# A change to a kernel

A Trainium2 kernel in Tile. Each change is traced through the code before it is run; then its result is given, and at the end why.

## The inputs

From the reference program:

~~~python
kernel_name = 'mk_adj_preln_d2_adj_256_1b63d0'
def setup_inputs(seed: int = 0):
    np.random.seed(seed)
    _w = jnp.asarray
    def _rec_inputs():
        import jax
        import jax.numpy as jnp
        _gk = jax.random.key(seed)
        x = -0.000929 + 1 * jax.random.normal(jax.random.fold_in(_gk, 1), (16, 1024, 256), jnp.float32)
        _w = (1.0 + jnp.arange(1024, dtype=jnp.float32)) ** -0.5
        _w = _w / _w.mean()
        _pij = jnp.clip(0.03125 * _w[:, None] * _w[None, :], 0.0, 1.0)
        _a = jax.random.uniform(jax.random.fold_in(_gk, 2), (16, 1024, 1024)) < _pij
        adj = _a.astype(jnp.int32)
        return x, adj
    x, adj = _rec_inputs()
    def _L0_gnn_setup():
        import jax, jax.numpy as jnp
        import numpy as np
        B, N, E, H = (2, 2048, 256, 4)
        DK = E // H
        key = jax.random.key(seed)
        ks = jax.random.split(key, 7)
        xav = lambda k, shape, fan_in, fan_out: jax.random.uniform(k, shape, minval=-1.0, maxval=1.0, dtype=jnp.float32) * np.sqrt(6.0 / (fan_in + fan_out))
        return {'node_embeddings': jax.random.normal(ks[0], (B, N, E), dtype=jnp.float32), 'adjacency_matrices': jax.random.randint(ks[1], (B, N, N), 0, 2, dtype=jnp.int32), 'Wq': xav(ks[2], (H, E, DK), E, DK), 'Wk': xav(ks[3], (H, E, DK), E, DK), 'Wv': xav(ks[4], (H, E, DK), E, DK), 'Wo': xav(ks[5], (E, E), E, E), 'bo': jnp.zeros((E,), dtype=jnp.float32)}
    _L0_gnn_all = _L0_gnn_setup()
    _L0_gnn_in = {k: v for k, v in _L0_gnn_all.items() if k in ('Wq', 'Wk', 'Wv', 'Wo', 'bo', )}
    del _L0_gnn_all
    def _L1_gnn_setup():
        import math
        import jax, jax.numpy as jnp
        import numpy as np
        B, N, E, H = (1, 4096, 256, 8)
        D = E // H
        key = jax.random.key(seed)
        ks = jax.random.split(key, 10)
        s = 1.0 / math.sqrt(E)
        return {'x': jax.random.normal(ks[0], (B, N, E), dtype=jnp.float32), 'adjacency': jax.random.randint(ks[1], (B, N, N), 0, 2, dtype=jnp.int32), 'Wq': jax.random.normal(ks[2], (E, E), dtype=jnp.float32) * s, 'bq': jnp.zeros((E,), dtype=jnp.float32), 'Wk': jax.random.normal(ks[3], (E, E), dtype=jnp.float32) * s, 'bk': jnp.zeros((E,), dtype=jnp.float32), 'Wv': jax.random.normal(ks[4], (E, E), dtype=jnp.float32) * s, 'bv': jnp.zeros((E,), dtype=jnp.float32), 'Wo': jax.random.normal(ks[5], (E, E), dtype=jnp.float32) * s, 'bo': jnp.zeros((E,), dtype=jnp.float32)}
    _L1_gnn_all = _L1_gnn_setup()
    _L1_gnn_in = {k: v for k, v in _L1_gnn_all.items() if k in ('Wq', 'bq', 'Wk', 'bk', 'Wv', 'bv', 'Wo', 'bo', )}
    del _L1_gnn_all
    return {
        "x": x,
        "adj": adj,
        "L0_gnn_Wq": _L0_gnn_in["Wq"],
        "L0_gnn_Wk": _L0_gnn_in["Wk"],
        "L0_gnn_Wv": _L0_gnn_in["Wv"],
        "L0_gnn_Wo": _L0_gnn_in["Wo"],
        "L0_gnn_bo": _L0_gnn_in["bo"],
        "L1_gnn_Wq": _L1_gnn_in["Wq"],
        "L1_gnn_bq": _L1_gnn_in["bq"],
        "L1_gnn_Wk": _L1_gnn_in["Wk"],
        "L1_gnn_bk": _L1_gnn_in["bk"],
        "L1_gnn_Wv": _L1_gnn_in["Wv"],
        "L1_gnn_bv": _L1_gnn_in["bv"],
        "L1_gnn_Wo": _L1_gnn_in["Wo"],
        "L1_gnn_bo": _L1_gnn_in["bo"],
    }
~~~

## The kernel

This version passes the check below.

~~~python
import math
from contextlib import ExitStack
import concourse.bass as bass
import concourse.tile as tile
from concourse import mybir
from concourse.bass import ts
from concourse.masks import make_identity
from concourse._compat import with_exitstack
F32 = mybir.dt.float32
BF16 = mybir.dt.bfloat16
I32 = mybir.dt.int32
F8 = mybir.dt.float8e4
AF = mybir.ActivationFunctionType
ALU = mybir.AluOpType
PSUM = bass.MemoryType.PSUM
P = 128
EPS = 1e-5
HEADS = (4, 8)
LEAD = 2
LARGE = ("k", "q", "values", "end_half")
COUNTS = ("count", "count_added")
SUM_MIN, SUM_MAX = 1e-15, 1e15
BIG = 1e20
MASKED = 1e30
MIN_INIT = 1e28
class Weights:
    pass
def load_weights(nc, const, a):
    w, loads = Weights(), []
    def mat(src, name):
        t = const.tile([P, 2, 256], F32, tag=name, name=name)
        loads.append((t, src.rearrange("(c p) f -> p c f", p=P)))
        return t
    def row(src, name):
        t = const.tile([P, 256], F32, tag=name, name=name)
        loads.append((t, src.partition_broadcast(P)))
        return t
    def col(src, name):
        t = const.tile([P, 2], F32, tag=name, name=name)
        loads.append((t, src.rearrange("(c p) -> p c", p=P)))
        return t
    w.k, w.q, w.v, w.o = [], [], [], []
    def mats(layer):
        for kind, of in (("k", w.k), ("q", w.q), ("v", w.v), ("o", w.o)):
            of.append(mat(a[f"w{kind}{layer}"], f"w{kind}{layer}"))
    mats(0)
    w.bo = [row(a["bo0"], "bo0"), row(a["bo1"], "bo1")]
    w.bq = col(a["bq1"], "bq1")
    w.bk = col(a["bk1"], "bk1")
    w.bv = col(a["bv1"], "bv1")
    mats(1)
    w.ident = const.tile([P, P], F32, tag="ident", name="ident")
    make_identity(nc, w.ident)
    w.ones = const.tile([P, 64], F32, tag="ones", name="ones")
    nc.gpsimd.memset(w.ones, 1.0)
    w.mhalf = const.tile([P, 4], F32, tag="mhalf", name="mhalf")
    nc.gpsimd.memset(w.mhalf, -0.5)
    return w, loads
def fast_program(ctx, tc, a, w, loads, chk):
    nc = tc.nc
    x, adj, out = a["x"], a["adj"], a["out"]
    B, N, E = x.shape
    NT = N // P
    QH = N // 512
    xp = ctx.enter_context(tc.tile_pool(name="xp", bufs=3))
    adjp = ctx.enter_context(tc.tile_pool(name="adjp", bufs=1))
    actp = ctx.enter_context(tc.tile_pool(name="actp", bufs=2))
    work = ctx.enter_context(tc.tile_pool(name="work", bufs=2))
    pp = ctx.enter_context(tc.tile_pool(name="pp", bufs=2))
    small = ctx.enter_context(tc.tile_pool(name="small", bufs=2))
    ps_s = ctx.enter_context(tc.tile_pool(name="ps_s", bufs=3, space=PSUM))
    ps_o = ctx.enter_context(tc.tile_pool(name="ps_o", bufs=1, space=PSUM))
    dram = ctx.enter_context(
        tc.tile_pool(name="dram", bufs=4, space=bass.MemoryType.DRAM)
    )
    nc.vector.memset(chk, 1.0)
    nc.scalar.activation(chk, chk, AF.Identity)
    def psum_pair(name):
        return ps_s.tile([P, 2, 512], F32, tag="ps_s", name=name)
    xs = {}
    def open_x(b, half):
        t = xp.tile([P, 4, E], F32, tag=f"x{half}", name=f"x_{b}_{half}")
        nc.sync.dma_start(t, x[b, ts(half, 512), :].rearrange("(t p) e -> p t e", p=P))
        xs[b, half] = t
    class Mask:
        def __init__(self, b):
            self.b, self.src, self.flipped, self.m = b, {}, {}, {}
        def load(self, t, at=None):
            if at is None:
                at = adjp.tile([P, N], BF16, tag="adj", name=f"adj_{self.b}_{t}")
            self.src[t] = at
            nc.gpsimd.dma_start(at, adj[self.b, ts(t, P), :])
        def flip(self, t, to=None):
            if to is None:
                to = adjp.tile([P, NT, P], BF16, tag="adjT", name=f"adjT_{self.b}_{t}")
            self.flipped[t] = to
            nc.sync.dma_start_transpose(to, self.src.pop(t))
        def put(self, t):
            qh = t // 4
            if t % 4 == 0:
                self.m[qh] = actp.tile(
                    [P, NT, 512], F8, tag="mask", bufs=5, name=f"mask_{self.b}_{qh}"
                )
            nc.scalar.activation(
                self.m[qh][:, :, ts(t % 4, P)], self.flipped.pop(t), AF.Identity,
                bias=w.mhalf[:, 0:1], saturate=False,
            )
        def second(self, u):
            m = self.m[u // 4][:, ts(u % 4, 2), :]
            nc.vector.tensor_scalar(
                m, m, -0.5, 0.5, op0=ALU.not_equal, op1=ALU.subtract, saturate=False
            )
    class Inputs:
        def __init__(self, b, layer):
            self.b, self.layer, self.n = b, layer, f"{b}_{layer}"
            self.hn, self.hT, self.mv, self.rstd, self.shift = {}, {}, {}, {}, {}
            self.qT = {}
        def stats(self, half, tiles=range(4)):
            n = f"{self.n}_{half}"
            if 0 in tiles:
                self.mv[half] = small.tile([P, 4, 2], F32, tag="mv", name=f"mv_{n}")
            mv = self.mv[half]
            for i in tiles:
                stats = small.tile(
                    [P, nc.vector.BN_STATS_DIM], F32, tag="stats", name=f"st_{n}_{i}"
                )
                nc.vector.bn_stats(stats, xs[self.b, half][:, i, :])
                nc.vector.bn_aggr(mv[:, i, :], stats)
            if 3 in tiles:
                ve = small.tile([P, 4], F32, tag="ve", name=f"ve_{n}")
                nc.vector.tensor_scalar_add(ve, mv[:, :, 1], EPS)
                self.rstd[half] = small.tile([P, 4], F32, tag="rstd", bufs=4, name=f"rstd_{n}")
                nc.gpsimd.tensor_tensor(self.rstd[half], ve, w.mhalf, ALU.pow)
                less = small.tile([P, 4], F32, tag="less", name=f"less_{n}")
                nc.vector.tensor_scalar_mul(less, mv[:, :, 0], -1.0)
                self.shift[half] = small.tile([P, 4], F32, tag="shift", bufs=4, name=f"shift_{n}")
                nc.gpsimd.tensor_mul(self.shift[half], less, self.rstd[half])
        def norm(self, half, tiles=range(4)):
            n = f"{self.n}_{half}"
            if 0 in tiles:
                self.hn[half] = work.tile([P, 4, E], F32, tag="hn", bufs=1, name=f"hn_{n}")
            for i in tiles:
                nc.scalar.activation(
                    self.hn[half][:, i, :], xs[self.b, half][:, i, :], AF.Relu,
                    bias=self.shift[half][:, i : i + 1], scale=self.rstd[half][:, i : i + 1],
                )
        def add_bias(self, half):
            rows = xs[self.b, half]
            nc.gpsimd.dma_start(
                rows, w.bo[self.layer].unsqueeze(1).to_broadcast([P, 4, E]), accum_op=ALU.add
            )
        def turn(self, half):
            hn = self.hn.pop(half)
            self.hT[half] = actp.tile([P, 2, 512], F32, tag="hT", name=f"hT_{self.n}_{half}")
            pt = psum_pair(f"ph_{self.n}_{half}")
            for c in range(2):
                for i in range(4):
                    nc.tensor.transpose(pt[:, c, ts(i, P)], hn[:, i, ts(c, P)], w.ident)
            nc.scalar.copy(self.hT[half], pt)
        def kq(self, half, is_q):
            if half == 0 and not is_q:
                self.kT = actp.tile([P, 2, N], F32, tag="kT", name=f"kT_{self.n}")
                self.v = actp.tile([P, NT, E], F32, tag="v", name=f"v_{self.n}")
            if is_q:
                to = self.qT[half] = actp.tile(
                    [P, 2, 512], F32, tag="qT", bufs=3, name=f"qT_{self.n}_{half}"
                )
            else:
                to = self.kT[:, :, ts(half, 512)]
            wt = w.q if is_q else w.k
            pq = psum_pair(f"pq_{self.n}_{half}_{int(is_q)}")
            for m in range(2):
                for c in range(2):
                    nc.tensor.matmul(
                        pq[:, m, :], wt[self.layer][:, c, ts(m, P)], self.hT[half][:, c, :],
                        start=(c == 0), stop=(c == 1),
                    )
            if self.layer == 0:
                if is_q:
                    nc.vector.tensor_copy(to, pq)
                else:
                    nc.scalar.copy(to, pq)
            else:
                for m in range(2):
                    if is_q:
                        nc.vector.tensor_scalar_add(to[:, m, :], pq[:, m, :], w.bq[:, m : m + 1])
                    else:
                        nc.scalar.activation(
                            to[:, m, :], pq[:, m, :], AF.Identity, bias=w.bk[:, m : m + 1]
                        )
        def k(self, half):
            self.kq(half, False)
        def q(self, half):
            self.kq(half, True)
        def values(self, half):
            pv = psum_pair(f"pv_{self.n}_{half}").rearrange("p a (t e) -> p (a t) e", e=E)
            for i in range(4):
                for c in range(2):
                    nc.tensor.matmul(
                        pv[:, i, :], self.hT[half][:, c, ts(i, P)], w.v[self.layer][:, c, :],
                        start=(c == 0), stop=(c == 1),
                    )
            nc.scalar.copy(self.v[:, ts(half, 4), :], pv)
    class Step:
        pass
    class Group:
        def __init__(self, inp, mask, qh, g, half):
            self.inp, self.mask, self.qh, self.g, self.half = inp, mask, qh, g, half
            self.layer = inp.layer
            self.D = E // HEADS[self.layer]
            self.per = P // self.D
            self.scale = 1.0 / math.sqrt(self.D)
            self.n = f"{inp.n}_{qh}_{g}"
            self.n_f = self.per * 512 // P
            self.last = qh == QH - 1 and g == 1
            self.hurry = False
            self.brief = self.last
        def steps(self):
            n_j = NT if self.layer else NT // 2
            for j in range(n_j):
                st = Step()
                st.gr, st.j, st.n, st.last = self, j, f"{self.n}_{j}", j == n_j - 1
                yield st
        def count(self, p, start, stop):
            if start:
                self.s = ps_o.tile([P, 512], F32, tag="pz", name=f"pz_{self.n}")
            for r in range(self.per):
                nc.tensor.matmul(
                    self.s[r * self.D : (r + 1) * self.D, :], w.ones[:, : self.D], p[:, r, :],
                    start=start, stop=stop,
                )
        def count_added(self):
            self.count(self.t, True, True)
        def copy_out(self):
            self.ob = work.tile([P, 512], F32, tag="o", name=f"o_{self.n}")
            nc.scalar.copy(self.ob, self.o)
        def lanes(self, t):
            return t.rearrange("r (c f) -> (r c) f", f=self.n_f)
        def spread(self):
            s = work.tile([P, 512], F32, tag="s", bufs=1, name=f"s_{self.n}")
            nc.scalar.copy(s, self.s)
            sd = dram.tile([self.per, 512], F32, tag=f"sd{self.layer}", name=f"sd_{self.n}")
            nc.sync.dma_start(sd, s.rearrange("(r d) q -> r d q", d=self.D)[:, 0, :])
            self.sn = small.tile([P, self.n_f], F32, tag="sn", name=f"sn_{self.n}")
            nc.sync.dma_start(self.sn, self.lanes(sd))
        def invert(self):
            vn = small.tile([P, self.n_f], F32, tag="vn", name=f"vn_{self.n}")
            nc.vector.reciprocal(vn, self.sn)
            vd = dram.tile([self.per, 512], F32, tag=f"vd{self.layer}", name=f"vd_{self.n}")
            nc.sync.dma_start(self.lanes(vd), vn)
            self.inv = work.tile([P, 512], F32, tag="inv", bufs=1, name=f"inv_{self.n}")
            for r in range(self.per):
                nc.sync.dma_start(
                    self.inv[r * self.D : (r + 1) * self.D, :], vd[r].partition_broadcast(self.D)
                )
        def test(self):
            c = chk[:, : self.n_f]
            for bound, op in ((SUM_MIN, ALU.is_ge), (SUM_MAX, ALU.is_le)):
                nc.vector.scalar_tensor_tensor(
                    out=c, in0=self.sn, scalar=bound, in1=c, op0=op, op1=ALU.mult
                )
        def normalize(self):
            if self.g == 0:
                self.half.cat = work.tile([P, 2, 512], F32, tag="cat", bufs=1, name=f"cat_{self.n}")
            nc.gpsimd.tensor_mul(self.half.cat[:, self.g, :], self.ob, self.inv)
        def finish(self):
            inp, qh = self.inp, self.qh
            inv = work.tile([P, 512], F32, tag="inv", bufs=1, name=f"inv_{self.n}")
            py = psum_pair(f"py_{self.n}").rearrange("p a (t e) -> p (a t) e", e=E)
            rows, cat = xs[inp.b, qh], self.half.cat
            dst = out[inp.b, ts(qh, 512), :].rearrange("(t p) e -> p t e", p=P)
            for h in range(2):
                q = ts(h, 256)
                nc.vector.reciprocal(inv[:, q], self.s[:, q])
                nc.vector.tensor_mul(cat[:, self.g, q], self.ob[:, q], inv[:, q])
                for i in (2 * h, 2 * h + 1):
                    for c in range(2):
                        nc.tensor.matmul(
                            py[:, i, :], cat[:, c, ts(i, P)], w.o[self.layer][:, c, :],
                            start=(c == 0), stop=(c == 1),
                        )
            for h in range(2):
                t = ts(h, 2)
                nc.vector.tensor_add(rows[:, t, :], py[:, t, :], rows[:, t, :])
                nc.sync.dma_start(dst[:, t, :], rows[:, t, :])
        def end_half(self):
            inp, qh = self.inp, self.qh
            py = psum_pair(f"py_{self.n}").rearrange("p a (t e) -> p (a t) e", e=E)
            for i in range(4):
                for c in range(2):
                    nc.tensor.matmul(
                        py[:, i, :], self.half.cat[:, c, ts(i, P)], w.o[self.layer][:, c, :],
                        start=(c == 0), stop=(c == 1),
                    )
            rows = xs[inp.b, qh]
            nc.vector.tensor_add(rows, py, rows)
            if self.layer:
                nc.sync.dma_start(
                    out[inp.b, ts(qh, 512), :].rearrange("(t p) e -> p t e", p=P), rows
                )
    def scores(st):
        gr = st.gr
        D = gr.D
        st.ps = [psum_pair(f"ps_{st.n}_{i}") for i in range(2)]
        st.blocks = []
        for i in range(4):
            r, kt = (i, st.j) if gr.layer else (i % 2, 2 * st.j + i // 2)
            st.blocks.append((r, kt))
            nc.tensor.matmul(
                st.ps[i // 2][:, i % 2, :],
                gr.inp.kT[r * D : (r + 1) * D, gr.g, ts(kt, P)],
                gr.inp.qT[gr.qh][r * D : (r + 1) * D, gr.g, :],
                start=True, stop=True,
            )
    def exponentials(st, between):
        gr = st.gr
        odd = st.j % 2
        st.p = pp.tile([P, 4, 512], F32, tag=f"p{odd}", bufs=2 if odd else 7, name=f"p_{st.n}")
        for i in range(2):
            half = st.p[:, ts(i, 2), :]
            kt = st.blocks[2 * i][1]
            nc.vector.scalar_tensor_tensor(
                out=half,
                in0=gr.mask.m[gr.qh][:, kt, :].unsqueeze(1).to_broadcast([P, 2, 512]),
                scalar=BIG, in1=st.ps[i], op0=ALU.mult, op1=ALU.min,
            )
            nc.scalar.activation(half, half, AF.Exp, scale=gr.scale)
            if i == 0:
                for f in between:
                    f()
    def weigh(st):
        gr = st.gr
        D = gr.D
        if st.j == 0:
            gr.o = ps_o.tile([P, 512], F32, tag="po", name=f"po_{gr.n}")
        for i, (r, kt) in enumerate(st.blocks):
            h = gr.g * gr.per + r
            nc.tensor.matmul(
                gr.o[r * D : (r + 1) * D, :], gr.inp.v[:, kt, h * D : (h + 1) * D],
                st.p[:, i, :], start=(kt == 0), stop=(kt == NT - 1),
            )
    def add_tiles(one, two):
        a, b = one.p[:, 0:2, :], one.p[:, 2:4, :]
        nc.vector.tensor_add(a, a, b)
        engine = nc.vector if one.j else nc.gpsimd
        engine.tensor_add(b, two.p[:, 0:2, :], two.p[:, 2:4, :])
        nc.gpsimd.tensor_add(a, a, b)
        if one.j:
            nc.gpsimd.tensor_add(a, a, one.gr.t)
        one.gr.t = a
    def layer_steps(inp, mask):
        steps = []
        for qh in range(QH):
            half = Step()
            for g in range(2):
                steps += Group(inp, mask, qh, g, half).steps()
        return steps
    class Stream:
        def __init__(self, steps):
            self.steps, self.due = steps, {}
        def large(self, i):
            return any(
                f.__name__ in LARGE for f, _ in self.due.get(i, [])
            )
        def later(self, i, f, *args):
            self.due.setdefault(i, []).append((f, args))
        def rank(self, entry):
            return entry[0].__name__ in ("turn", *LARGE)
        def run(self):
            steps = self.steps
            n = len(steps)
            waiting = []
            for i in range(n + LEAD):
                now = steps[i] if i < n else None
                if i >= LEAD:
                    waiting.append(steps[i - LEAD])
                if now:
                    scores(now)
                copies = []
                if i % 2 or not self.large(i):
                    for st in waiting:
                        weigh(st)
                    for st in waiting:
                        if st.gr.layer:
                            self.count_steps(i, st)
                        if st.last:
                            copies.append(st.gr.copy_out)
                            self.end_group(i, st.gr)
                    waiting = []
                due = self.due.pop(i, [])
                for f, args in due:
                    if f.__name__ in COUNTS:
                        f(*args)
                if now:
                    exponentials(now, copies)
                else:
                    for f in copies:
                        f()
                if i % 2 and 3 <= i <= n and steps[i - 2].gr.layer == 0:
                    add_tiles(steps[i - 3], steps[i - 2])
                for f, args in sorted(due, key=self.rank):
                    if f.__name__ not in COUNTS:
                        f(*args)
            while self.due:
                for f, args in self.due.pop(min(self.due)):
                    f(*args)
        def accumulate(self, one, two):
            nc.gpsimd.dma_start(one, two, accum_op=ALU.add)
        def count_steps(self, i, st):
            gr, j = st.gr, st.j
            if gr.hurry and j >= NT - 2:
                if st.last:
                    self.counted(i, gr)
                gr.count(st.p, False, st.last)
            elif j % 2:
                one = self.steps[i - LEAD - 1].p
                if not gr.brief and j == 7:
                    self.accumulate(gr.two, gr.one)
                nc.gpsimd.tensor_add(one, one, st.p)
                if gr.hurry:
                    self.later(i + 2, gr.count, one, j == 1, False)
                elif j == 1:
                    gr.one = one
                elif j == 3:
                    self.accumulate(one, gr.one)
                    gr.one = one
                    if gr.brief:
                        self.later(i + 6, gr.count, one, True, False)
                elif gr.brief:
                    self.later(i + (4 if j == 5 else 2), gr.count, one, False, st.last)
                elif j == 5:
                    gr.two = one
                else:
                    self.later(i + 3, self.accumulate, one, gr.two)
                    self.later(i + 8, gr.count, one, True, True)
        def counted(self, i, gr):
            for entry in [e for e in self.due.get(i, []) if e[0] == gr.count]:
                self.due[i].remove(entry)
                gr.count(*entry[1])
        def end_group(self, i, gr):
            if gr.hurry:
                for f in (gr.spread, gr.finish, gr.test):
                    self.later(i, f)
                return
            if gr.layer == 0:
                self.later(i + 4, gr.count_added)
                at = 4, 5, 7, 9
            else:
                at = (2, 4, 6, 9) if gr.brief else (8, 10, 12, 15)
            for k, f in zip(at, (gr.spread, gr.invert, gr.normalize)):
                self.later(i + k, f)
            self.later(i + at[1] + 1, gr.test)
            if gr.g == 1:
                self.later(i + at[3], gr.end_half)
    def open_w(n):
        for _ in range(n):
            t, src = loads.pop(0)
            nc.sync.dma_start(t, src)
    masks = [Mask(b) for b in range(B)]
    inputs = [[Inputs(b, layer) for b in range(B)] for layer in range(2)]
    mask, inp = masks[0], inputs[0][0]
    open_x(0, 0)
    stage = [pp.tile([P, 4, N], BF16, tag="p0", bufs=7, name=f"adj_0{i}") for i in range(4)]
    stage_t = pp.tile([P, 4, NT, P], BF16, tag="p1", bufs=2, name="adjT_0")
    def load(u):
        masks[u // NT].load(u % NT, stage[u // 4][:, u % 4, :])
    for u in range(4):
        load(u)
    open_w(3)
    open_x(0, 1)
    inp.stats(0)
    inp.norm(0)
    inp.stats(1)
    inp.turn(0)
    def flip(u):
        masks[u // NT].flip(u % NT, stage_t[:, u, :, :] if u < 4 else None)
    def put(u):
        masks[u // NT].put(u % NT)
    flip(0)
    flip(1)
    open_w(1)
    inp.k(0)
    inp.norm(1)
    for u in range(4, NT):
        load(u)
    inp.q(0)
    inp.turn(1)
    put(0)
    put(1)
    inp.values(0)
    flip(2)
    open_x(1, 0)
    flip(3)
    open_w(5)
    open_x(1, 1)
    inp.k(1)
    put(2)
    put(3)
    inp.q(1)
    inp.values(1)
    open_w(len(loads))
    for half in range(QH):
        inp.add_bias(half)
    def bias_of_v():
        pb = psum_pair("pb")[:, 0, :E]
        for c in range(2):
            nc.tensor.matmul(
                pb, w.bv[:, c : c + 1].to_broadcast([P, P]), w.o[1][:, c, :],
                start=(c == 0), stop=(c == 1),
            )
        nc.vector.tensor_add(w.bo[1], pb, w.bo[1])
    steps = layer_steps(inputs[0][0], masks[0])
    first, second = {0: 0}, {}
    for b in range(B):
        if b + 1 < B:
            first[b + 1] = len(steps)
            steps += layer_steps(inputs[0][b + 1], masks[b + 1])
        second[b] = len(steps)
        steps += layer_steps(inputs[1][b], masks[b])
    for st in steps[-2 * NT :]:
        st.gr.brief = True
    steps[-1].gr.hurry = True
    stream = Stream(steps)
    later = stream.later
    def norms(inp, half, *at):
        for i, f in zip(at, (inp.stats, inp.stats, inp.norm, inp.norm)):
            later(i, f, half, (0, 1) if i in (at[0], at[2]) else (2, 3))
        later(at[3] + 1, inp.add_bias, half)
    def half_inputs(inp, half, *at):
        for i, f in zip(at, (inp.turn, inp.k, inp.q, inp.values)):
            later(i, f, half)
    for u in range(4, 2 * NT):
        if u >= NT:
            later(u - 7, load, u)
        later(u - 4, flip, u)
        later(u - 3, put, u)
    later(9, bias_of_v)
    norms(inputs[0][1], 0, 0, 1, 3, 4)
    half_inputs(inputs[0][1], 0, 5, 6, 8, 10)
    norms(inputs[0][1], 1, 3, 4, 6, 7)
    half_inputs(inputs[0][1], 1, 11, 12, 14, 16)
    for b in range(B - 1):
        mine, a, c = inputs[1][b], first[b + 1], second[b]
        if b == 0:
            norms(mine, 0, a + 3, a + 4, a + 6, a + 7)
            half_inputs(mine, 0, a + 9, a + 10, a + 12, a + 14)
            norms(mine, 1, a + 11, a + 12, a + 14, a + 15)
            half_inputs(mine, 1, c + 1, c + 3, c + 6, c + 4)
            for u in range(NT):
                later(a + 4 + u, masks[b].second, u)
        else:
            norms(mine, 0, a - 15, a - 14, a - 12, a - 11)
            half_inputs(mine, 0, a - 9, a + 2, a + 4, a + 6)
            norms(mine, 1, a - 11, a - 10, a - 8, a - 7)
            half_inputs(mine, 1, a - 3, a + 8, c, a + 12)
        for i, u in zip((2, 4, 8, 10, 12, 16, 20, 26), range(NT)):
            later(c + i, masks[b + 1].second, u)
        if b + 2 < B:
            other, mask = inputs[0][b + 2], masks[b + 2]
            later(a + 1, open_x, b + 2, 0)
            later(a + 11, open_x, b + 2, 1)
            if b == 0:
                norms(other, 0, a + 8, a + 9, a + 10, a + 11)
                half_inputs(other, 0, a + 13, c + 8, c + 12, c + 10)
            else:
                norms(other, 0, a + 11, a + 12, a + 13, a + 15)
                half_inputs(other, 0, c + 1, c + 4, c + 8, c + 12)
            norms(other, 1, c + 1, c + 2, c + 3, c + 5)
            half_inputs(other, 1, c + (13 if b == 0 else 7), c + 16, c + 20, c + 26)
            for i, t in zip((7, 12, 17, 22, 33, 37, 41, 45), range(NT)):
                later(a + i - 5 + (t > 4), mask.load, t)
                later(a + i - 2, mask.flip, t)
                later(a + i, mask.put, t)
        else:
            last, e = inputs[1][b + 1], c + 32
            norms(last, 0, c + 3, c + 4, c + 6, c + 7)
            half_inputs(last, 0, c + 9, c + 12, c + 16, c + 20)
            norms(last, 1, c + 11, c + 12, c + 14, c + 15)
            half_inputs(last, 1, c + 17, c + 24, e + 6, e + 4)
    stream.run()
def verdict(ctx, tc, w, chk):
    nc = tc.nc
    work = ctx.enter_context(tc.tile_pool(name="vwork", bufs=1))
    ps = ctx.enter_context(tc.tile_pool(name="vps", bufs=1, space=PSUM))
    row = work.tile([P, 1], F32, tag="row", name="row")
    nc.vector.tensor_reduce(row, chk, mybir.AxisListType.X, ALU.min)
    tot = ps.tile([1, 1], F32, tag="tot", name="tot")
    nc.tensor.matmul(tot, row, w.ones[:, 0:1], start=True, stop=True)
    bad = work.tile([1, 1], I32, tag="bad", name="bad")
    nc.vector.tensor_scalar(bad, tot, -1.0, float(P), op0=ALU.mult, op1=ALU.add)
    return bad
def careful_program(ctx, tc, a, w):
    nc = tc.nc
    x, adj, out = a["x"], a["adj"], a["out"]
    B, N, E = x.shape
    NT = N // P
    actp = ctx.enter_context(tc.tile_pool(name="cact", bufs=1))
    work = ctx.enter_context(tc.tile_pool(name="cwork", bufs=2))
    small = ctx.enter_context(tc.tile_pool(name="csmall", bufs=4))
    ps_s = ctx.enter_context(tc.tile_pool(name="cps_s", bufs=2, space=PSUM))
    ps_t = ctx.enter_context(tc.tile_pool(name="cps_t", bufs=2, space=PSUM))
    ps_o = ctx.enter_context(tc.tile_pool(name="cps_o", bufs=1, space=PSUM))
    def layer_of(b, layer, xt):
        H = HEADS[layer]
        D = E // H
        per = P // D
        scale = 1.0 / math.sqrt(D)
        hT = actp.tile([P, 2, N], F32, tag="hT", name=f"c_hT_{layer}")
        qT = actp.tile([P, 2, N], F32, tag="qT", name=f"c_qT_{layer}")
        kT = actp.tile([P, 2, N], F32, tag="kT", name=f"c_kT_{layer}")
        v = actp.tile([P, NT, E], F32, tag="v", name=f"c_v_{layer}")
        for t in range(NT):
            n = f"c_{layer}_{t}"
            stats = small.tile([P, nc.vector.BN_STATS_DIM], F32, tag="stats", name=f"st_{n}")
            nc.vector.bn_stats(stats, xt[:, t, :])
            mv = small.tile([P, 2], F32, tag="mv", name=f"mv_{n}")
            nc.vector.bn_aggr(mv, stats)
            ve = small.tile([P, 1], F32, tag="ve", name=f"ve_{n}")
            nc.vector.tensor_scalar_add(ve, mv[:, 1:2], EPS)
            rstd = small.tile([P, 1], F32, tag="rstd", name=f"rstd_{n}")
            nc.gpsimd.tensor_tensor(rstd, ve, w.mhalf[:, 0:1], ALU.pow)
            hn = work.tile([P, E], F32, tag="hn", name=f"hn_{n}")
            nc.vector.tensor_scalar(
                hn, xt[:, t, :], mv[:, 0:1], rstd, op0=ALU.subtract, op1=ALU.mult
            )
            pt = ps_t.tile([P, 2, P], F32, tag="t", name=f"pht_{n}")
            for c in range(2):
                nc.tensor.transpose(pt[:, c, :], hn[:, ts(c, P)], w.ident)
            nc.vector.tensor_scalar_max(hT[:, :, ts(t, P)], pt, 0.0)
        for t in range(NT):
            pv = ps_t.tile([P, E], F32, tag="t", name=f"c_pv_{layer}_{t}")
            for c in range(2):
                nc.tensor.matmul(
                    pv, hT[:, c, ts(t, P)], w.v[layer][:, c, :], start=(c == 0), stop=(c == 1)
                )
            nc.scalar.copy(v[:, t, :], pv)
        for half in range(N // 512):
            for m in range(2):
                for wt, dst in ((w.k[layer], kT), (w.q[layer], qT)):
                    is_q = dst is qT
                    pq = ps_t.tile(
                        [P, 512], F32, tag="t", name=f"c_pq_{layer}_{half}_{m}_{int(is_q)}"
                    )
                    for c in range(2):
                        nc.tensor.matmul(
                            pq, wt[:, c, ts(m, P)], hT[:, c, ts(half, 512)],
                            start=(c == 0), stop=(c == 1),
                        )
                    to = dst[:, m, ts(half, 512)]
                    if layer == 0:
                        nc.vector.tensor_scalar_mul(to, pq, -1.0 if is_q else 1.0)
                    elif is_q:
                        nc.vector.tensor_scalar(
                            to, pq, w.bq[:, m : m + 1], -1.0, op0=ALU.add, op1=ALU.mult
                        )
                    else:
                        nc.vector.tensor_scalar_add(to, pq, w.bk[:, m : m + 1])
        for t in range(NT):
            n = f"c_{layer}_{t}"
            ad = work.tile([P, N], I32, tag="ad", name=f"ad_{n}")
            nc.sync.dma_start(ad, adj[b, ts(t, P), :])
            mask = work.tile([P, N], F32, tag="mask", name=f"mask_{n}")
            nc.gpsimd.tensor_scalar(
                mask, ad, 0.0, MASKED,
                op0=ALU.is_le if layer == 0 else ALU.is_equal, op1=ALU.mult,
            )
            low = small.tile([P, H], F32, tag="low", name=f"low_{n}")
            tot = small.tile([P, H], F32, tag="tot", name=f"tot_{n}")
            o = ps_o.tile([P, H, D], F32, tag="o", name=f"po_{n}")
            for h in range(H):
                c, r0 = h // per, (h % per) * D
                s = ps_s.tile([P, N], F32, tag="s", name=f"ps_{n}_{h}")
                for half in range(N // 512):
                    nc.tensor.matmul(
                        s[:, ts(half, 512)], qT[r0 : r0 + D, c, ts(t, P)],
                        kT[r0 : r0 + D, c, ts(half, 512)], start=True, stop=True,
                    )
                sm = work.tile([P, N], F32, tag="sm", name=f"sm_{n}_{h}")
                nc.vector.tensor_tensor_reduce(
                    out=sm, in0=s, in1=mask, scale=scale, scalar=MIN_INIT,
                    op0=ALU.add, op1=ALU.min, accum_out=low[:, h : h + 1],
                )
                p = work.tile([P, N], F32, tag="p", name=f"p_{n}_{h}")
                nc.scalar.activation(
                    p, sm, AF.Exp, bias=low[:, h : h + 1], scale=-1.0,
                    accum_out=tot[:, h : h + 1],
                )
                for q in range(2):
                    pt = ps_t.tile([P, 4, P], F32, tag="t", name=f"ppt_{n}_{h}_{q}")
                    for k in range(4):
                        nc.tensor.transpose(pt[:, k, :], p[:, ts(4 * q + k, P)], w.ident)
                    sb = work.tile([P, 4, P], F32, tag="pT", name=f"pT_{n}_{h}_{q}")
                    nc.vector.tensor_copy(sb, pt)
                    for k in range(4):
                        kt = 4 * q + k
                        nc.tensor.matmul(
                            o[:, h, :], sb[:, k, :], v[:, kt, h * D : (h + 1) * D],
                            start=(kt == 0), stop=(kt == NT - 1),
                        )
            inv = small.tile([P, H], F32, tag="inv", name=f"inv_{n}")
            nc.vector.reciprocal(inv, tot)
            cat = work.tile([P, E], F32, tag="cat", name=f"cat_{n}")
            nc.vector.tensor_tensor(
                cat.rearrange("p (h d) -> p h d", h=H), o,
                inv.unsqueeze(2).to_broadcast([P, H, D]), ALU.mult,
            )
            pt = ps_t.tile([P, 2, P], F32, tag="t", name=f"pct_{n}")
            for c in range(2):
                nc.tensor.transpose(pt[:, c, :], cat[:, ts(c, P)], w.ident)
            catT = work.tile([P, 2, P], F32, tag="catT", name=f"catT_{n}")
            nc.vector.tensor_copy(catT, pt)
            py = ps_t.tile([P, E], F32, tag="t", name=f"py_{n}")
            for c in range(2):
                nc.tensor.matmul(
                    py, catT[:, c, :], w.o[layer][:, c, :], start=(c == 0), stop=(c == 1)
                )
            y = work.tile([P, E], F32, tag="y", name=f"y_{n}")
            nc.vector.tensor_add(y, py, w.bo[layer])
            nc.vector.tensor_add(xt[:, t, :], xt[:, t, :], y)
    with tc.For_i(0, B, 1) as b:
        xt = actp.tile([P, NT, E], F32, tag="x", name="c_x")
        nc.sync.dma_start(xt, x[b, :, :].rearrange("(t p) e -> p t e", p=P))
        for layer in range(2):
            layer_of(b, layer, xt)
        nc.sync.dma_start(out[b, :, :].rearrange("(t p) e -> p t e", p=P), xt)
@with_exitstack
def kernel_body(
    ctx: ExitStack,
    tc: tile.TileContext,
    x: bass.AP,
    adj: bass.AP,
    wq0: bass.AP,
    wk0: bass.AP,
    wv0: bass.AP,
    wo0: bass.AP,
    bo0: bass.AP,
    wq1: bass.AP,
    bq1: bass.AP,
    wk1: bass.AP,
    bk1: bass.AP,
    wv1: bass.AP,
    bv1: bass.AP,
    wo1: bass.AP,
    bo1: bass.AP,
    out: bass.AP,
):
    nc = tc.nc
    a = dict(
        x=x, adj=adj, wq0=wq0, wk0=wk0, wv0=wv0, wo0=wo0, bo0=bo0, wq1=wq1, bq1=bq1,
        wk1=wk1, bk1=bk1, wv1=wv1, bv1=bv1, wo1=wo1, bo1=bo1, out=out,
    )
    B = x.shape[0]
    const = ctx.enter_context(tc.tile_pool(name="const", bufs=1))
    w, loads = load_weights(nc, const, a)
    chk = const.tile([P, 16], F32, tag="chk", name="chk")
    with ExitStack() as fast, tc.manual_schedule():
        fast_program(fast, tc, a, w, loads, chk)
    bad = verdict(ctx, tc, w, chk)
    flag = nc.values_load(bad[0:1, 0:1], min_val=0, max_val=P)
    with tc.If(flag > 0):
        with ExitStack() as careful:
            careful_program(careful, tc, a, w)
_OUT = ((16, 1024, 256), "float32")
def kernel(**inputs):
    import numpy as _np
    import concourse.bacc as _bacc
    import concourse.tile as _tile
    from concourse import mybir as _mybir
    from concourse.bass_utils import run_bass_kernel_spmd as _run
    def given(name):
        return _np.asarray(inputs[name])
    def heads_last(w):
        return w.transpose(1, 0, 2).reshape(w.shape[1], -1)
    laid = {
        "x": given("x"),
        "adj": given("adj"),
        "wq0": heads_last(given("L0_gnn_Wq")),
        "wk0": heads_last(given("L0_gnn_Wk")),
        "wv0": heads_last(given("L0_gnn_Wv")),
        "wo0": given("L0_gnn_Wo").T,
        "bo0": given("L0_gnn_bo"),
        "wq1": given("L1_gnn_Wq").T,
        "bq1": given("L1_gnn_bq"),
        "wk1": given("L1_gnn_Wk").T,
        "bk1": given("L1_gnn_bk"),
        "wv1": given("L1_gnn_Wv").T,
        "bv1": given("L1_gnn_bv"),
        "wo1": given("L1_gnn_Wo").T,
        "bo1": given("L1_gnn_bo"),
    }
    nc = _bacc.Bacc("TRN2", target_bir_lowering=False, num_devices=1)
    arrays, args = {}, []
    for name, a in laid.items():
        a = _np.ascontiguousarray(a)
        arrays[f"in_{name}_dram"] = a
        args.append(
            nc.dram_tensor(
                f"in_{name}_dram", a.shape, _mybir.dt.from_np(a.dtype), kind="ExternalInput"
            ).ap()
        )
    shape, dtype = _OUT
    args.append(
        nc.dram_tensor(
            "out_0_dram", shape, _mybir.dt.from_np(_np.dtype(dtype)), kind="ExternalOutput"
        ).ap()
    )
    with _tile.TileContext(nc) as tc:
        kernel_body(tc, *args)
    r = _run(nc, [arrays], core_ids=[0])
    return r.results[0]["out_0_dram"]
~~~

## The check

Each version is built for the chip and then run in the instruction-level simulator with its race detector on. The run must end, and the outputs must be finite and agree with the reference within bounds. A version can fail by a data race, a semaphore race, a deadlock, NaN or inf, wrong values, a read of memory that it has not written, or a refusal by the build. The simulator fills memory that was never written with NaN and refuses most reads of bytes that still belong to an earlier tile. Tile gives a tile its slot at its first write; tiles of one tag take their slots in the order in which the code first writes them, while other ready work may be reordered; a deadlock over slots is found when the kernel is built. The race detector takes semaphore waits and drains, with what follows from them, as order. Queue order serves between TensorE's matmuls and transposes, except in the row-tile case below; on another engine it does not order a compute instruction's write after an earlier compute instruction's read, whatever the distance. It also counts as data races, when nothing orders them, two engines on one PSUM bank and 32-partition quadrant, reads included; two matmuls from different row tiles of one tiling mode into one bank and quadrant; and two Pool instructions in which different Q7 cores both read or both write the same 16 partitions, the cores being counted from each operand's start partition. A wait on an engine's compute instruction covers its earlier compute instructions. Most reads of SBUF or PSUM bytes last written under another tensor's name are refused, padding included.

## Change 1, to the kernel above

~~~diff
--- before.py
+++ after.py
@@ -188,6 +188,12 @@
                         nc.scalar.activation(
                             to[:, m, :], pq[:, m, :], AF.Identity, bias=w.bk[:, m : m + 1]
                         )
+        def test(self):
+            c = chk[:, : self.sums.shape[1]]
+            for bound, op in ((SUM_MIN, ALU.is_ge), (SUM_MAX, ALU.is_le)):
+                nc.vector.scalar_tensor_tensor(
+                    out=c, in0=self.sums, scalar=bound, in1=c, op0=op, op1=ALU.mult
+                )
         def k(self, half):
             self.kq(half, False)
         def q(self, half):
@@ -232,8 +238,9 @@
         def count_added(self):
             self.count(self.t, True, True)
         def copy_out(self):
-            self.ob = work.tile([P, 512], F32, tag="o", name=f"o_{self.n}")
-            nc.scalar.copy(self.ob, self.o)
+            if self.g == 0:
+                self.half.cat = work.tile([P, 2, 512], F32, tag="cat", name=f"cat_{self.n}")
+            nc.scalar.copy(self.half.cat[:, self.g, :], self.o)
         def lanes(self, t):
             return t.rearrange("r (c f) -> (r c) f", f=self.n_f)
         def spread(self):
@@ -241,7 +248,12 @@
             nc.scalar.copy(s, self.s)
             sd = dram.tile([self.per, 512], F32, tag=f"sd{self.layer}", name=f"sd_{self.n}")
             nc.sync.dma_start(sd, s.rearrange("(r d) q -> r d q", d=self.D)[:, 0, :])
-            self.sn = small.tile([P, self.n_f], F32, tag="sn", name=f"sn_{self.n}")
+            inp, k = self.inp, 2 * self.qh + self.g
+            if k == 0:
+                inp.sums = small.tile(
+                    [P, 4 * self.n_f], F32, tag=f"sums{self.layer}", bufs=1, name=f"sums_{inp.n}"
+                )
+            self.sn = inp.sums[:, k * self.n_f : (k + 1) * self.n_f]
             nc.sync.dma_start(self.sn, self.lanes(sd))
         def invert(self):
             vn = small.tile([P, self.n_f], F32, tag="vn", name=f"vn_{self.n}")
@@ -253,16 +265,9 @@
                 nc.sync.dma_start(
                     self.inv[r * self.D : (r + 1) * self.D, :], vd[r].partition_broadcast(self.D)
                 )
-        def test(self):
-            c = chk[:, : self.n_f]
-            for bound, op in ((SUM_MIN, ALU.is_ge), (SUM_MAX, ALU.is_le)):
-                nc.vector.scalar_tensor_tensor(
-                    out=c, in0=self.sn, scalar=bound, in1=c, op0=op, op1=ALU.mult
-                )
         def normalize(self):
-            if self.g == 0:
-                self.half.cat = work.tile([P, 2, 512], F32, tag="cat", bufs=1, name=f"cat_{self.n}")
-            nc.gpsimd.tensor_mul(self.half.cat[:, self.g, :], self.ob, self.inv)
+            o = self.half.cat[:, self.g, :]
+            nc.gpsimd.tensor_mul(o, o, self.inv)
         def finish(self):
             inp, qh = self.inp, self.qh
             inv = work.tile([P, 512], F32, tag="inv", bufs=1, name=f"inv_{self.n}")
@@ -272,7 +277,7 @@
             for h in range(2):
                 q = ts(h, 256)
                 nc.vector.reciprocal(inv[:, q], self.s[:, q])
-                nc.vector.tensor_mul(cat[:, self.g, q], self.ob[:, q], inv[:, q])
+                nc.vector.tensor_mul(cat[:, self.g, q], cat[:, self.g, q], inv[:, q])
                 for i in (2 * h, 2 * h + 1):
                     for c in range(2):
                         nc.tensor.matmul(
@@ -439,17 +444,18 @@
                 gr.count(*entry[1])
         def end_group(self, i, gr):
             if gr.hurry:
-                for f in (gr.spread, gr.finish, gr.test):
+                for f in (gr.spread, gr.finish, gr.inp.test):
                     self.later(i, f)
                 return
             if gr.layer == 0:
                 self.later(i + 4, gr.count_added)
-                at = 4, 5, 7, 9
+                at = 4, 6, 8, 11
             else:
-                at = (2, 4, 6, 9) if gr.brief else (8, 10, 12, 15)
+                at = (2, 5, 8, 11) if gr.brief else (8, 10, 13, 17)
             for k, f in zip(at, (gr.spread, gr.invert, gr.normalize)):
                 self.later(i + k, f)
-            self.later(i + at[1] + 1, gr.test)
+            if gr.last:
+                self.later(i + (7 if gr.layer else 37), gr.inp.test)
             if gr.g == 1:
                 self.later(i + at[3], gr.end_half)
     def open_w(n):
@@ -542,41 +548,43 @@
     for b in range(B - 1):
         mine, a, c = inputs[1][b], first[b + 1], second[b]
         if b == 0:
-            norms(mine, 0, a + 3, a + 4, a + 6, a + 7)
-            half_inputs(mine, 0, a + 9, a + 10, a + 12, a + 14)
-            norms(mine, 1, a + 11, a + 12, a + 14, a + 15)
+            norms(mine, 0, a + 5, a + 6, a + 8, a + 9)
+            half_inputs(mine, 0, a + 11, a + 12, a + 14, a + 14)
+            norms(mine, 1, a + 13, a + 14, a + 15, c)
             half_inputs(mine, 1, c + 1, c + 3, c + 6, c + 4)
-            for u in range(NT):
-                later(a + 4 + u, masks[b].second, u)
         else:
             norms(mine, 0, a - 15, a - 14, a - 12, a - 11)
-            half_inputs(mine, 0, a - 9, a + 2, a + 4, a + 6)
+            half_inputs(mine, 0, a - 9, a, a + 4, a + 6)
             norms(mine, 1, a - 11, a - 10, a - 8, a - 7)
-            half_inputs(mine, 1, a - 3, a + 8, c, a + 12)
-        for i, u in zip((2, 4, 8, 10, 12, 16, 20, 26), range(NT)):
-            later(c + i, masks[b + 1].second, u)
+            half_inputs(mine, 1, a - 3, a + 8, c, a + 10)
+        for i, u in zip((2, 4, 6, 8, 10, 11, 12, 14), range(NT)):
+            later(a + i, masks[b].second, u)
         if b + 2 < B:
             other, mask = inputs[0][b + 2], masks[b + 2]
             later(a + 1, open_x, b + 2, 0)
             later(a + 11, open_x, b + 2, 1)
             if b == 0:
-                norms(other, 0, a + 8, a + 9, a + 10, a + 11)
-                half_inputs(other, 0, a + 13, c + 8, c + 12, c + 10)
+                norms(other, 0, a + 14, a + 15, c + 2, c + 3)
+                half_inputs(other, 0, c + 5, c + 8, c + 10, c + 14)
+                norms(other, 1, c + 3, c + 4, c + 6, c + 7)
+                half_inputs(other, 1, c + 9, c + 16, c + 20, c + 26)
             else:
                 norms(other, 0, a + 11, a + 12, a + 13, a + 15)
-                half_inputs(other, 0, c + 1, c + 4, c + 8, c + 12)
-            norms(other, 1, c + 1, c + 2, c + 3, c + 5)
-            half_inputs(other, 1, c + (13 if b == 0 else 7), c + 16, c + 20, c + 26)
+                half_inputs(other, 0, c + 1, c + 6, c + 8, c + 10)
+                norms(other, 1, c + 1, c + 2, c + 3, c + 5)
+                half_inputs(other, 1, c + 7, c + 16, c + 20, c + 26)
             for i, t in zip((7, 12, 17, 22, 33, 37, 41, 45), range(NT)):
                 later(a + i - 5 + (t > 4), mask.load, t)
                 later(a + i - 2, mask.flip, t)
                 later(a + i, mask.put, t)
         else:
             last, e = inputs[1][b + 1], c + 32
-            norms(last, 0, c + 3, c + 4, c + 6, c + 7)
-            half_inputs(last, 0, c + 9, c + 12, c + 16, c + 20)
-            norms(last, 1, c + 11, c + 12, c + 14, c + 15)
-            half_inputs(last, 1, c + 17, c + 24, e + 6, e + 4)
+            norms(last, 0, c + 5, c + 6, c + 8, c + 9)
+            half_inputs(last, 0, c + 11, c + 14, c + 16, c + 20)
+            norms(last, 1, c + 13, c + 14, c + 16, c + 17)
+            half_inputs(last, 1, c + 19, c + 24, e + 6, e + 4)
+            for u in range(NT):
+                later(c + 8 + 2 * u, masks[b + 1].second, u)
     stream.run()
 def verdict(ctx, tc, w, chk):
     nc = tc.nc
@@ -752,7 +760,7 @@
     B = x.shape[0]
     const = ctx.enter_context(tc.tile_pool(name="const", bufs=1))
     w, loads = load_weights(nc, const, a)
-    chk = const.tile([P, 16], F32, tag="chk", name="chk")
+    chk = const.tile([P, 64], F32, tag="chk", name="chk")
     with ExitStack() as fast, tc.manual_schedule():
         fast_program(fast, tc, a, w, loads, chk)
     bad = verdict(ctx, tc, w, chk)
~~~

### Trace

1. Hunks in order.
- `Inputs.test` added: reads the whole `self.sums`, updates `chk[:, : self.sums.shape[1]]` on VectorE.
- `copy_out`: tag "o" gone; ScalarE copies `self.o` into `half.cat[:, g, :]`; tag "cat" now has the pool's 2 slots.
- `spread`: `sn` becomes column block `k = 2*qh+g` of `inp.sums`, tags "sums0" [128,32] and "sums1" [128,64], `bufs=1`.
- `Group.test` removed; `normalize` multiplies `cat` in place on GpSimd.
- `finish`: in-place multiply on `cat`.
- `end_group`: offsets (4,6,8,11), brief (2,5,8,11), else (8,10,13,17); `inp.test` only for `gr.last`, at i+7 or i+37, in the hurry group at i.
- Schedule of `norms`, `half_inputs`, `second` moved; touches tags x0, x1, hn, hT, kT, v, qT, mask, mv, rstd, shift.
- `chk` widened to 64 columns.

2. Stream indices. A layer-0 block has 16 steps, a layer-1 block 32. first[1]=16, second[0]=32, first[2]=64, second[1]=80; always c=a+16, and the next a is c+32. The last blocks: second[14]=704, second[15]=e=736, n=768. A group's last step has an odd index s, so i=s+2 is odd and `end_group` runs there. For a layer-0 block at F: i=F+5, F+9, F+13, F+17. For a layer-1 block at S: i=S+9, S+17, S+25, S+33.

3. Shapes and space. Layer 0: per=2, n_f=8, sums 32 columns; layer 1: per=4, n_f=16, sums 64 columns, equal to `chk`'s 64. `nc.vector.memset(chk, 1.0)` covers all. "cat" grows 4 KiB per partition; "o" (2×2 KiB) goes. Sums add 384 B, `chk` 192 B, "sn" leaves. Growth is small.

4. Layer-0 test: is `sums0` full, and is its slot free in time? Spreads run at i+4: F+9, F+13, F+17, F+21; the test runs at F+17+37=F+54. All four blocks are written. The next layer-0 block is at F+48, first spread F+57: after the test. That holds for F=16, 64 and onward.

5. The first two blocks are only 16 apart. Block F=0 (batch 0) tests at 54. Block F=16 (batch 1) has its first spread at 25, where `k == 0` opens `sums_1_0` under tag "sums0", `bufs=1`, and `nc.sync.dma_start(self.sn, self.lanes(sd))` is its first write. The slot belongs to `sums_0_0` until its last reader, the test written at step 54, is done. So the write of step 25 waits on a VectorE instruction of step 54.

6. Can the test of step 54 run early? Its own inputs are ready after step 21: `sums_0_0` and `chk`. The program is traced under `tc.manual_schedule()`, whose definition is not printed; the whole `Stream` with its `later` indices only has meaning if the written order is the issue order per engine. The Trainium skill (PSUM — Partial Sum Buffer) states that the VectorE queue is strict FIFO. Ahead of the test on VectorE stands `nc.vector.reciprocal(vn, self.sn)` of step 27, which reads the block that the step-25 DMA writes. Cycle: DMA(25) needs the slot, the slot needs test(54), test(54) stands behind reciprocal(27), reciprocal(27) needs DMA(25). With both tiles in the one slot, only a hoist of the test past that reciprocal breaks it.

7. Layer-1 test: `gr.last` is qh=1, g=1, with `brief = last`. End at S+33; spread at i+2=S+35; count at `i + 2` for j=7, and COUNTS run first in the step. Test at S+40. Other spreads: S+17, S+25, S+33. All written. The next layer-1 first spread is at S+48+17. For S=704, the next block is 736, whose first group is non-brief: spread at 753, after the test at 744. Closed.

8. Final block. Groups in steps[-16:] are brief: group 2 ends at 761, spread 763, invert 766, normalize 769. The hurry group ends at i=769; due[769] holds normalize first, then spread, finish, `inp.test`. `copy_out` runs before them through `copies`. Blocks 0..3 are written at 753, 761, 763, 769 before the test. `cat[:, 0]` is normalized before `finish` reads it. In order.

9. "cat" with 2 slots. Layer-0 at F: half 0 first written F+5, freed by `end_half` at F+9+11=F+20; half 1 written F+13, freed F+28. With F=0 then F=16: the third tile is written at 21 (after 20), the fourth at 29 (after 28). Those free at 36 and 44; layer 1 at S=32 writes at 41 and 57. Layer-1 half 0 frees at S+17+17=S+34, half 1 at S+33+11=S+44. The next layer-0 block at S+32 writes at S+37 and S+45: each one after a release. For e=S+32: writes at S+41 and S+57. No cycle here.

10. "inv" (`bufs=1`), invert to normalize. Layer 0: F+11..13, F+15..17, F+19..21, F+23..25. Layer 1: S+19..22, S+27..30, S+35..38, S+38..41. At S+38 group 2's normalize was queued at S+25, before the brief invert: correct order. Next layer-0 invert at S+43. "pz": counts at S+33, S+35, then S+41, each spread in the same step. Closed.

11. Residual order: do layer-1 norms follow `end_half`? b=0: `end_half` at 20 and 28; stats at a+5=21 and a+13=29. For b≥1: block F=a-48 ends at a-28, a-20; norms at a-15, a-11. Last batch: F=c-16 ends at c+4, c+12; norms at c+5, c+13. All later.

12. `open_x` slots (3 per tag). `open_x(b+2, 0)` at a+1 needs x0 of batch b-1, whose layer-1 block is S=a-32: `end_half` at S+34=a+2, one step later (was a+0). The load is on the sync queue, and so is the store `nc.sync.dma_start(out[...], rows)` that frees the slot. First case b=1: a=64, load at 65, store of batch 0 at 66. x1: load at a+11, store at S+44=a+12 (was a+10). Under written order the load stands ahead of the store it needs: a second cycle over slots, at steps 65/66 and 75/76.

13. Masks. `second` for batch b runs a+2..a+14, after its layer-0 block (ended a-33, or at 15 for b=0) and before c. Each u covers once. Last batch: c+8..c+22, after F's end at c-1 and before e. Closed.

14. Projections, briefly. b=0, `mine` half 1: norm tiles at a+15 and c, turn c+1, k c+3, values c+4; key tile 4 is scored at c+4, after k. q(1) at c+6 precedes its use at c+16. "hn": `other` norm half 0 first writes at c+2, after turn c+1; turn c+5, next norm c+6. No unwritten read found.

15. Weighing. Data order, shapes and operands close. Two slot faults remain: "sums0" at step 25 against the test at 54, and x0/x1 loads placed one step ahead of the stores that free them. Both are cycles when written order is kept per engine; both could dissolve only if the scheduler reorders around them, which a manually ordered stream makes unlikely. The "sums0" cycle comes first, and a deadlock over slots is reported at build. The forecast is deadlock.

Verdict before the run: it deadlocks (chance of passing: 14 in 100).

### Result

The version was refused by the build.

~~~text
ValueError: Not enough space for pool "small" with 1 kb per partition, max_allocated=0 in MemoryType.SB. There was 0.71875 kb per partition left
  Pool allocated at kernel.py:70
  line 816, in kernel: kernel_body(tc, *args)
~~~

## Trying a fix

The build says that pool "small" needs 1 kb per partition and 0.71875 kb is left. With slots padded to 32 B, the tags recount to 1024 B: mv, stats, ve, less 64 each; rstd, shift 128 each; vn 128; sums0 128; sums1 256. The two sums tags, in place of sn's 128, add 256 B, and the wider `chk` takes 192 B ahead of the pool. A repair must free at least 288 B. One shared sums tag frees 128, computing `ve` and `less` in place in `mv` frees 128, one slot of vn frees 64. The batched test and the wide `chk` then stay. A shared slot needs each test before the next block's first spread, which also removes the cycle of steps 5 and 6. The loads of step 12 stand before the stores that free their slots, so they move behind them.

~~~diff
--- before.py
+++ after.py
@@ -128,10 +128,10 @@
                 nc.vector.bn_aggr(mv[:, i, :], stats)
             if 3 in tiles:
-                ve = small.tile([P, 4], F32, tag="ve", name=f"ve_{n}")
-                nc.vector.tensor_scalar_add(ve, mv[:, :, 1], EPS)
+                ve = mv[:, :, 1]
+                nc.vector.tensor_scalar_add(ve, ve, EPS)
                 self.rstd[half] = small.tile([P, 4], F32, tag="rstd", bufs=4, name=f"rstd_{n}")
                 nc.gpsimd.tensor_tensor(self.rstd[half], ve, w.mhalf, ALU.pow)
-                less = small.tile([P, 4], F32, tag="less", name=f"less_{n}")
-                nc.vector.tensor_scalar_mul(less, mv[:, :, 0], -1.0)
+                less = mv[:, :, 0]
+                nc.vector.tensor_scalar_mul(less, less, -1.0)
                 self.shift[half] = small.tile([P, 4], F32, tag="shift", bufs=4, name=f"shift_{n}")
                 nc.gpsimd.tensor_mul(self.shift[half], less, self.rstd[half])
@@ -252,10 +252,10 @@
             if k == 0:
                 inp.sums = small.tile(
-                    [P, 4 * self.n_f], F32, tag=f"sums{self.layer}", bufs=1, name=f"sums_{inp.n}"
+                    [P, 4 * self.n_f], F32, tag="sums", bufs=1, name=f"sums_{inp.n}"
                 )
             self.sn = inp.sums[:, k * self.n_f : (k + 1) * self.n_f]
             nc.sync.dma_start(self.sn, self.lanes(sd))
         def invert(self):
-            vn = small.tile([P, self.n_f], F32, tag="vn", name=f"vn_{self.n}")
+            vn = small.tile([P, self.n_f], F32, tag="vn", bufs=1, name=f"vn_{self.n}")
             nc.vector.reciprocal(vn, self.sn)
             vd = dram.tile([self.per, 512], F32, tag=f"vd{self.layer}", name=f"vd_{self.n}")
@@ -456,5 +456,5 @@
                 self.later(i + k, f)
             if gr.last:
-                self.later(i + (7 if gr.layer else 37), gr.inp.test)
+                self.later(i + 7, gr.inp.test)
             if gr.g == 1:
                 self.later(i + at[3], gr.end_half)
@@ -562,6 +562,6 @@
         if b + 2 < B:
             other, mask = inputs[0][b + 2], masks[b + 2]
-            later(a + 1, open_x, b + 2, 0)
-            later(a + 11, open_x, b + 2, 1)
+            later(a + 3, open_x, b + 2, 0)
+            later(a + 13, open_x, b + 2, 1)
             if b == 0:
                 norms(other, 0, a + 14, a + 15, c + 2, c + 3)
~~~

The pool falls to 704 B of the 736 B left. A layer-0 test runs at F+24, after its last spread at F+21 and before the next block's first spread, at F+25 at the earliest; a layer-1 test at S+40 precedes the spread at S+41. Loads at a+3 and a+13 follow the stores at a+2 and a+12. The risks are a margin of one step for the shared slot and a fault that the space error hid. With the other slots recounted as closed, passing is likely. Chance of passing: 77 in 100.

The patched version passed the check.

The run confirms that the patched version builds and passes the check; it was not run on a chip. The patch cures the space fault and keeps the batched test. It gives up the layer-0 test's 37-step delay, separate sums slots for the two layers and the second vn slot. The earlier tests and the moved loads were tested together with the space cuts, so neither slot cycle of the trace is proven.

## Why change 1 failed

The deciding rule is the build's: a pool must fit in what the earlier pools of the partition left, and each slot counts at its padded size times `bufs`. Before the change these lines were protected by 160 B of slack: "small" took 768 B of the 928 B then left to it. The change asks for 448 B more, since the 4 KiB that "cat" gains cancels against "o".

On a chip. The build refuses this version, so no program exists and nothing reaches a chip.

The trace in hindsight. Step 3 went wrong: "Sums add 384 B, `chk` 192 B, "sn" leaves. Growth is small." The increments are right, but headroom was assumed and not counted.

The printed shapes of the failing version give, per partition: const 19,584, xp 24,576, adjp 4,096, actp 73,728, work 16,384, pp 73,728, together 212,096 B. The Trainium skill (SBUF — State Buffer) puts the usable space at about 208 KiB, 212,992 B. That leaves 896 B for a pool of 1,024 B. The message leaves 160 B less, which the printed code does not explain; either figure refuses. The `bufs=7` tiles of 8 KiB under "p0" were the sign of a full SBUF.

Steps 5, 6 and 12 recount correctly (25 against 54, 65 against 66, 75 against 76). Those deadlocks are likely, but no run showed them: the refusal came first, and the patched version has neither cycle. Step 15 leaves out the space fault and is wrong in its forecast of deadlock, since pool allocation stopped the build.

To carry over. When a change adds a tag or widens a tile, add up the SBUF pools that are open at the same time, per partition (padded slot size × `bufs`), against the roughly 208 KiB usable before calling the growth small; a kernel tuned to fill SBUF may have under 200 B spare. Rank a space overflow above a slot deadlock, since here pool allocation refused first.
